# A change to a kernel

A Trainium2 kernel in raw Bass. Each change is traced through the code before it is run; then its result is given, and at the end why.

## The inputs

From the reference program:

~~~python
kernel_name = 'mk_perceiver_d2_seqx_r8_1d320a'
~~~

The reference program's inputs, by name, type and shape:

~~~text
x: float32 [64, 64, 128]
ctx_1024: float32 [64, 128, 128]
mask_BxS2_bf1: bool [64, 128]
L0_xattn_Wq: float32 [128, 128]
L0_xattn_bq: float32 [128]
L0_xattn_Wk: float32 [128, 128]
L0_xattn_bk: float32 [128]
L0_xattn_Wv: float32 [128, 128]
L0_xattn_bv: float32 [128]
L0_xattn_Wo: float32 [128, 128]
L0_xattn_bo: float32 [128]
L0_attn_Wqkv: float32 [128, 384]
L0_attn_bqkv: float32 [384]
L0_attn_Wg: float32 [128, 341]
L0_attn_bg: float32 [341]
L0_attn_Wu: float32 [128, 341]
L0_attn_bu: float32 [341]
L0_attn_Wd: float32 [341, 128]
L0_attn_bd: float32 [128]
L0_attn_g1: float32 [128]
L0_attn_b1: float32 [128]
L0_attn_g2: float32 [128]
L0_attn_b2: float32 [128]
L0_ffn_gate_w: float32 [16, 128]
L0_ffn_w_gate_up: float32 [16, 128, 128]
L0_ffn_w_down: float32 [16, 64, 128]
L0_ffn_shared_w_gate: float32 [352, 128]
L0_ffn_shared_w_up: float32 [352, 128]
L0_ffn_shared_w_down: float32 [128, 352]
L0_ffn_shared_gate_w: float32 [1, 128]
L1_xattn_Wq: float32 [128, 128]
L1_xattn_bq: float32 [128]
L1_xattn_Wk: float32 [128, 128]
L1_xattn_bk: float32 [128]
L1_xattn_Wv: float32 [128, 128]
L1_xattn_bv: float32 [128]
L1_xattn_Wo: float32 [128, 128]
L1_xattn_bo: float32 [128]
L1_ffn_Wg: float32 [128, 8]
L1_ffn_Ws1: float32 [128, 256]
L1_ffn_Ws3: float32 [128, 256]
L1_ffn_Ws2: float32 [256, 128]
L1_ffn_We1: float32 [8, 128, 256]
L1_ffn_We3: float32 [8, 128, 256]
L1_ffn_We2: float32 [8, 256, 128]
~~~

## The kernel

This version passes the check below. Parts that the changes do not touch are left out, as marked.

~~~python
from contextlib import ExitStack, contextmanager
import numpy as np
import concourse.bass as bass
from concourse import mybir
F32 = mybir.dt.float32
F32R = mybir.dt.float32r
BF16 = mybir.dt.bfloat16
U8 = mybir.dt.uint8
ALU = mybir.AluOpType
ACT = mybir.ActivationFunctionType
AX = mybir.AxisListType
P = 128
B, S, D = 64, 64, 128
SK = 128
H, DH = 16, 8
T = B * S // P
CH = 512
NC = B * S // CH
TPC = CH // P
G, J = 4, 4
# ... lines 21 to 24 left out
def head_constants():
    sel = np.zeros((P, G, 4, P), np.float32)
    for g in range(G):
        for which, blocks in enumerate(((0, 1), (2, 3), (0, 2), (1, 3))):
            for r in blocks:
# ... lines 30 to 35 left out
    for row in range(P):
        mask4[row, row % W32 // DH] = 1.0
    return sel.reshape(P, -1), selm.reshape(64, -1), mask4
def spread_constants(experts_of_block):
    m = np.zeros((P, len(experts_of_block), P), np.float32)
    for f, row in enumerate(experts_of_block):
        for col, e in enumerate(row):
# ... lines 43 to 49 stand in the diff
def after(eng, sem, count):
    if not isinstance(count, int) or count > 0:
        eng.wait_ge(sem, count)
def in_pairs(eng, n, step, peel=1):
    for p in range(peel):
        step(2 * p, 0)
        step(2 * p + 1, 1)
# ... lines 57 to 70 left out
def span(start, n):
    return slice(start, start + n) if isinstance(start, int) else bass.ds(start, n)
def cols(ap, at, n):
# ... lines 74 to 77 left out
def f32(ap):
    return ap.bitcast(F32)
class Mem:
    def __init__(self, nc, stack, name):
        self.nc, self.stack, self.name, self.sems = nc, stack, name, []
    def sb(self, name, shape, dt=F32):
        return self.stack.enter_context(self.nc.sbuf_tensor(f"{self.name}_{name}", shape, dt))
    def ps(self, name, shape, dt=F32):
        return self.stack.enter_context(self.nc.psum_tensor(f"{self.name}_{name}", shape, dt))
    def sem(self, name):
        s = self.nc.alloc_semaphore(f"{self.name}_{name}")
        self.sems.append(s)
        return s
# ... lines 91 to 97 left out
def layernorm(nc, name, src, eps, ident, xnT=None, nat=None, gain=None, shift=None, add_to=None):
    with phase(nc, name) as m:
# ... lines 100 to 107 left out
        stats_done, aggr_done = m.sem("stats_done"), m.sem("aggr_done")
        power_set, ve_ready, rstd_ready = m.sem("power_set"), m.sem("ve_ready"), m.sem("rstd_ready")
        shifts_ready, normed, scaled, xn_ready = (m.sem("shifts_ready"), m.sem("normed"), m.sem("scaled"),
                                                  m.sem("xn_ready"))
        turned, added = m.sem("turned"), m.sem("added")
# ... lines 113 to 116 left out
        with nc.Block() as block:
            @block.vector
            def _(dve):
                def shift_of(k):
                    dve.wait_ge(rstd_ready, k + 1)
                    dve.scalar_tensor_tensor(out=shifts[:, tiles(k)], in0=meanvar[:, tiles(k), 0], scalar=-1.0,
                                             in1=rstd[:, tiles(k)], op0=ALU.mult, op1=ALU.mult).then_inc(shifts_ready, 1)
                def scale(k):
                    dve.wait_ge(normed, k + 1)
                    dve.tensor_tensor(xn(k), xn(k), cols(gain[:, :], 1, TPC), ALU.mult).then_inc(scaled, 1)
# ... lines 127 to 132 left out
                def evacuate(k):
                    dve.wait_ge(turned, k + 1)
# ... lines 135 to 175 left out
            if xnT is not None:
                @block.tensor
                def _(pe):
                    for k in range(NC):
# ... lines 180 to 182 left out
                        op.then_inc(turned, 1)
def load(nc, name, pairs):
    with phase(nc, name) as m:
        loaded = m.sem("loaded")
        with nc.Block() as block:
            @block.sync
            def _(sp):
                for dst, src in pairs[0::2]:
                    sp.dma_start(dst, src).then_inc(loaded, 16)
                sp.wait_ge(loaded, 16 * len(pairs))
            @block.scalar
            def _(act):
                for dst, src in pairs[1::2]:
                    act.dma_start(dst, src).then_inc(loaded, 16)
def transpose_all(nc, name, jobs, ident):
    with phase(nc, name) as m:
        bank = m.ps("bank", [P, 2, TPC, P])
        turned, evacuated = m.sem("turned"), m.sem("evacuated")
        groups = [jobs[i:i + TPC] for i in range(0, len(jobs), TPC)]
        with nc.Block() as block:
            @block.tensor
            def _(pe):
                for n, group in enumerate(groups):
# ... lines 206 to 209 left out
                    op.then_inc(turned, 1)
            @block.vector
            def _(dve):
                for n, group in enumerate(groups):
                    dve.wait_ge(turned, n + 1)
                    for i, (dst, src) in enumerate(group):
                        p, q = src.shape
                        dve.tensor_copy(dst, bank[0:q, n % 2, i, 0:p]).then_inc(evacuated, 1)
def split(nc, name, jobs):
    with phase(nc, name) as m:
        hi_done = m.sem("hi_done")
        with nc.Block() as block:
            @block.vector
            def _(dve):
                for n, (hi, lo, a) in enumerate(jobs):
                    dve.tensor_copy(hi, a).then_inc(hi_done, 1)
                for n, (hi, lo, a) in enumerate(jobs):
                    if lo is not None:
                        dve.wait_ge(hi_done, n + 1)
                        dve.tensor_tensor(lo, a, f32(hi), ALU.subtract)
def keys_values(nc, name, ctx, Kh, Kl, V, WkT, WvT, bk, bv_all, ident, mask=None):
    n = B * SK // CH
    per = CH // SK
    with phase(nc, name) as m:
        ctx_nat = m.sb("ctx_nat", [P, 2, per, D])
        ctxT = m.sb("ctxT", [P, 2, CH])
        keep = m.sb("keep", [P, 2, CH], U8)
        y = m.sb("y", [P, 2, CH])
        bank_t, bank_k, bank_v = m.ps("bank_t", [P, 2, CH]), m.ps("bank_k", [P, 2, CH]), m.ps("bank_v", [P, 2, CH])
# ... lines 239 to 262 stand in the diff
                    op.then_inc(turned, 1)
                def chunk(c, par):
                    if not (isinstance(c, int) and c + 1 >= n):
                        turn(c + 1, 1 - par)
                    pe.wait_ge(ctxT_ready, c + 1)
                    after(pe, y_ready, c - 1)
                    pe.matmul(bank_k[:, par, :], WkT[:, :], ctxT[:, par, :], start=True, stop=True).then_inc(k_done, 1)
                    after(pe, v_stored, c - 1)
                    for i in range(per):
# ... lines 272 to 274 left out
                turn(0, 0)
                in_pairs(pe, n, chunk)
            @block.scalar
            def _(act):
                def chunk(c, par):
                    act.wait_ge(turned, c + 1)
                    after(act, v_done, c - 1)
# ... lines 282 to 290 stand in the diff
            def _(dve):
                def chunk(c, par):
                    dve.wait_ge(k_done, c + 1)
# ... lines 294 to 300 stand in the diff
                        dve.tensor_scalar(y[:, par, :], bank_k[:, par, :], bk[:, 0:1], None, ALU.add).then_inc(y_ready, 1)
                    dve.wait_ge(v_done, c + 1)
                    dve.tensor_tensor(V[:, span(c * per, per), :],
                                      bank_v[:, par, :].rearrange("p (i d) -> p i d", d=D),
                                      cols(bv_all[:, :], 1, per), ALU.add).then_inc(v_stored, 1)
                    if not (isinstance(c, int) and c == 0):
                        low(c - 1, 1 - par)
                def low(c, par):
                    dve.wait_ge(hi_ready, c + 1)
                    dve.tensor_tensor(Kl[:, span(c * CH, CH)], y[:, par, :], f32(Kh[:, span(c * CH, CH)]),
                                      ALU.subtract).then_inc(lo_ready, 1)
                in_pairs(dve, n, chunk)
                low(n - 1, 1)
def half(c, par):
    return (c - par) // 2 + 1
def queries(nc, name, xnT, Qh, Ql, WqT, bq):
    with phase(nc, name) as m:
        bank = m.ps("bank", [P, 2, CH])
        y = m.sb("y", [P, 2, CH])
        q_done, y_ready, hi_ready, lo_ready = m.sem("q_done"), m.sem("y_ready"), m.sem("hi_ready"), m.sem("lo_ready")
        with nc.Block() as block:
# ... lines 322 to 329 left out
            def _(act):
                def chunk(k, par):
                    act.wait_ge(q_done, k + 1)
                    after(act, lo_ready, k - 1)
                    act.activation(y[:, par, :], bank[:, par, :], ACT.Identity, bias=bq[:, 0:1]).then_inc(y_ready, 1)
                in_pairs(act, NC, chunk)
            @block.vector
            def _(dve):
                def chunk(k, par):
                    dve.wait_ge(y_ready, k + 1)
                    dve.tensor_copy(Qh[:, span(k * CH, CH)], y[:, par, :]).then_inc(hi_ready, 1)
                    dve.wait_ge(hi_ready, k + 1)
                    dve.tensor_tensor(Ql[:, span(k * CH, CH)], y[:, par, :], f32(Qh[:, span(k * CH, CH)]),
                                      ALU.subtract).then_inc(lo_ready, 1)
                in_pairs(dve, NC, chunk)
def attention(nc, name, Kh, Kl, V, Qh, Ql, AT, con, nk, scale, den_eps=None, mask=None, mask_bias=None):
# ... lines 346 to 350 left out
    ident, sel, selm, mask4 = con["ident"], con["sel"], con["selm"], con["mask4"]
    with phase(nc, name) as m:
# ... lines 353 to 365 left out
        ps_o = m.ps("ps_o", [P, 2, J, S])
        ps_t = m.ps("ps_t", [P, P])
        k_done, q_done, k_copied, q_copied = m.sem("k_done"), m.sem("q_done"), m.sem("k_copied"), m.sem("q_copied")
        mp_done, mx_done, mneg_ready = m.sem("mp_done"), m.sem("mx_done"), m.sem("mneg_ready")
        mt_done, mt_hi, mt_ready = m.sem("mt_done"), m.sem("mt_hi"), m.sem("mt_ready")
        st_done, addm_done, exp_done = m.sem("st_done"), m.sem("addm_done"), m.sem("exp_done")
        pv_done, own_ready, summed = m.sem("pv_done"), m.sem("own_ready"), m.sem("summed")
        eps_added, inverted, at_ready = m.sem("eps_added"), m.sem("inverted"), m.sem("at_ready")
        v_copied, set_up = m.sem("v_copied"), m.sem("set_up")
        if mask is not None:
# ... lines 376 to 378 left out
            mask_in, mrow_ready = [m.sem("mask_in0"), m.sem("mask_in1")], m.sem("mrow_ready")
# ... lines 380 to 387 left out
        with nc.Block() as block:
            @block.tensor
            def _(pe):
# ... lines 391 to 420 left out
                def unit(u, i, e):
                    pe.wait_ge(mneg_ready, u + 1)
                    pe.transpose(ps_t[:, :], mneg[:, i % 2, :], ident[:, :]).then_inc(mt_done, 1)
# ... lines 424 to 456 left out
                pe.wait_ge(set_up, 3 if own else 4 if mask is not None else 2)
# ... lines 458 to 465 left out
            def _(act):
# ... lines 467 to 471 left out
                def spread(u, i, e):
# ... lines 473 to 478 left out
                def load_mask(u, i):
                    after(act, mrow_ready, u - 1)
                    act.dma_start(mrow8[:, i % 2], mask[span(u, 1), :]).then_inc(mask_in[i % 2], 16)
                def unit(u, i, e):
# ... lines 483 to 490 left out
                    if mask_bias is not None:
                        act.activation(out, src, ACT.Exp, scale=scale, bias=mask_bias[:, span(u, 1)]).then_inc(exp_done, 1)
# ... lines 493 to 529 left out
            def _(dve):
                def mask_row(u, i):
                    dve.wait_ge(mask_in[i % 2], half(u, i % 2) * 16)
                    after(dve, mp_done, u - 1)
                    dve.tensor_scalar(mrow[0:1, i % 2], mrow8[:, i % 2], -MASKED_UNSCALED, MASKED_UNSCALED,
                                      ALU.mult, ALU.add).then_inc(mrow_ready, 1)
# ... lines 536 to 538 left out
                def negate(u, i):
                    dve.wait_ge(mx_done, u + 1)
                    after(dve, mt_done, u - 1)
                    dve.tensor_scalar(mneg[:, i % 2, 0:64].rearrange("p (a b) -> p a b", a=2)[:, :, 0:PAIRS],
                                      cols(mx[:, i % 2], 1, 2), -1.0, None, ALU.mult).then_inc(mneg_ready, 1)
                def minus_max_hi(u, i):
                    dve.wait_ge(mt_done, u + 1)
                    after(dve, addm_done, u - 1)
                    dve.tensor_copy(mt2[:, i % 2], ps_t[0:64, :]).then_inc(mt_hi, 1)
# ... lines 548 to 592 left out
                dve.wait_ge(set_up, 4 if mask is not None else 2)
# ... lines 594 to 605 left out
def project_add(nc, name, AT, x, ident, WT=None, bias=None):
    with phase(nc, name) as m:
        bank, bank_t = m.ps("bank", [P, 2, CH]), m.ps("bank_t", [P, 2, TPC, D])
        y = m.sb("y", [P, 2, CH])
        projected, y_ready, turned, added = m.sem("projected"), m.sem("y_ready"), m.sem("turned"), m.sem("added")
        with nc.Block() as block:
            @block.tensor
            def _(pe):
                def chunk(k, par):
# ... lines 615 to 618 left out
                    pe.wait_ge(y_ready, k + 1)
# ... lines 620 to 622 left out
                    op.then_inc(turned, 1)
                in_pairs(pe, NC, chunk)
            @block.scalar
            def _(act):
                def chunk(k, par):
                    after(act, turned, k - 1)
                    if WT is not None:
                        act.wait_ge(projected, k + 1)
                        act.activation(y[:, par, :], bank[:, par, :], ACT.Identity, bias=bias[:, 0:1]).then_inc(y_ready, 1)
                    else:
                        act.activation(y[:, par, :], AT[:, span(k * CH, CH)], ACT.Copy).then_inc(y_ready, 1)
                in_pairs(act, NC, chunk)
            @block.vector
            def _(dve):
                def chunk(k, par):
                    dve.wait_ge(turned, k + 1)
# ... lines 639 to 641 left out
def route(nc, name, xnT, gateT, E, combT, ident, sigmoid_gate, shared_gate):
    EX = E + 1 if shared_gate else E
    LOW, HIT = -3.0e38, 3.2e38
    with phase(nc, name) as m:
# ... lines 646 to 657 left out
        logits_done, lT_ready, turned, L_ready = m.sem("logits_done"), m.sem("lT_ready"), m.sem("turned"), m.sem("L_ready")
        step, act_step, best_done, marked_done = m.sem("step"), m.sem("act_step"), m.sem("best_done"), m.sem("marked_done")
        prepared, comb_ready, c_turned, c_hi, c_lo = (m.sem("prepared"), m.sem("comb_ready"), m.sem("c_turned"),
                                                      m.sem("c_hi"), m.sem("c_lo"))
        with nc.Block() as block:
# ... lines 663 to 668 left out
            def _(pe):
                def chunk(k, par):
# ... lines 671 to 677 left out
                    op.then_inc(turned, 1)
# ... lines 679 to 686 left out
            def _(act):
                def chunk(k, par):
                    act.wait_ge(logits_done, k + 1)
                    after(act, turned, k - 1)
                    act.activation(lT[:, par, :], bank[:, par, :], ACT.Copy).then_inc(lT_ready, 1)
                in_pairs(act, NC, chunk)
                if sigmoid_gate:
                    act.wait_ge(L_ready, NC)
# ... lines 695 to 701 left out
            def _(dve):
# ... lines 703 to 708 left out
                def chunk(k, par):
                    dve.wait_ge(turned, k + 1)
                    dve.tensor_copy(L[:, span(k * TPC, TPC), :], bank_t[:, par, :, 0:EX]).then_inc(L_ready, 1)
                in_pairs(dve, NC, chunk)
                dve.wait_ge(L_ready, NC)
# ... lines 714 to 742 left out
                chain(dve.scalar_tensor_tensor(out=marked[:, :, 0:E], in0=marked[:, :, 0:E], scalar=HIT,
                                               in1=numerators, op0=ALU.is_equal, op1=ALU.mult))
                chained()
                for at in (0, 32):
                    dve.tensor_tensor(C[:, :, at:at + E], marked[:, :, 0:E], den[:, :, 0:1].broadcast_to([P, T, E]),
                                      ALU.mult).then_inc(comb_ready, 1)
# ... lines 749 to 753 left out
                    dve.tensor_copy(C[:, :, 0:64].rearrange("p t (a e) -> p t a e", a=2)[:, :, :, E:EX],
                                    cols(e1[:, :, E:EX], 2, 2)).then_inc(comb_ready, 1)
                for k in range(NC):
                    dve.wait_ge(c_turned, k + 1)
                    out = combT[:, span(k * CH, CH)]
                    dve.tensor_copy(out, bank_c[:, k % 2, :]).then_inc(c_hi, 1)
                    dve.wait_ge(c_hi, k + 1)
# ... lines 761 to 785 stand in the diff
                        pe.wait_ge(x_ready, k + 1)
                    after(pe, sg_ready, n - 1)
                    for w, xs, start in ((gh, Xh, True), (gl, Xh, False), (gh, Xl, False)):
                        op = pe.matmul(ps_g[0:r, b, :], w, xs[:, par, :], start=start, stop=not start and xs is Xl)
                    op.then_inc(g_done, 1)
                    after(pe, hm_ready, n - 1)
# ... lines 792 to 832 stand in the diff
                        if bg is None:
                            op = act.activation(sg[0:r, b, :], ps_g[0:r, b, :], ACT.Silu)
# ... lines 835 to 851 stand in the diff
                def halves(k, par):
                    after(dve, u_done, (k - 1) * F)
                    src = xnT[:, span(k * CH, CH)]
# ... lines 855 to 891 stand in the diff
                    dve.scalar_tensor_tensor(out=xs, in0=ps_t[:, :, :], scalar=out_scale, in1=xs,
# ... lines 893 to 898 stand in the diff
        tT = m.sb("tT", [P, 2, P])
        qa, qb, qe, qp = (m.sb(s, [P, 2, P]) for s in ("qa", "qb", "qe", "qp"))
        kv = m.sb("kv", [P, 2, 2 * D + 1])
        ka, ke, kp = (m.sb(s, [P, 2, D]) for s in ("ka", "ke", "kp"))
        state = m.sb("state", [P, 2, 2, D + 1])
        den = m.sb("den", [P, 2, 1])
        ps_q, ps_kv = m.ps("ps_q", [P, 2, 512]), m.ps("ps_kv", [P, 2, 512])
        ps_s, ps_n = m.ps("ps_s", [P, 2, 512]), m.ps("ps_n", [P, 2, 512])
        set_up, tT_ready, qkv_done = m.sem("set_up"), m.sem("tT_ready"), m.sem("qkv_done")
        q_min, q_max, kv_read, k_min = m.sem("q_min"), m.sem("q_max"), m.sem("kv_read"), m.sem("k_min")
        exp_done, features, state_done = m.sem("exp_done"), m.sem("features"), m.sem("state_done")
        state_ready, num_done, den_step, x1_ready = (m.sem("state_ready"), m.sem("num_done"), m.sem("den_step"),
                                                     m.sem("x1_ready"))
        with nc.Block() as block:
            @block.gpsimd
            def _(pool):
                pool.memset(kv[:, :, 2 * D:], 1.0).then_inc(set_up, 1)
                def tile(t, par):
                    after(pool, qkv_done, t - 1)
                    pool.wait_ge(set_up, 1)
                    pool.tensor_copy(tT[:, par, :], xnT[:, span(t * P, P)]).then_inc(tT_ready, 1)
                in_pairs(pool, T, tile)
            @block.tensor
            def _(pe):
# ... lines 923 to 928 left out
                def tile(t, par):
# ... lines 930 to 933 left out
                    for s in range(2):
                        rows = slice(S * s, S * s + S)
# ... lines 936 to 947 left out
            def _(act):
                def tile(t, par):
# ... lines 950 to 956 left out
                    act.activation(state[:, par, :, :], ps_s[:, :, 0:D + 1], ACT.Copy).then_inc(state_ready, 1)
                in_pairs(act, T, tile)
            @block.vector
            def _(dve):
# ... lines 961 to 978 left out
                def divide(t, par):
# ... lines 980 to 984 left out
                    dve.scalar_tensor_tensor(out=x1[:, t, :], in0=ps_n[:, par, 0:D], scalar=den[:, par, 0:1],
                                             in1=xn[:, t, :], op0=ALU.mult, op1=ALU.add).then_inc(x1_ready, 1)
# ... lines 987 to 994 left out
def centre(nc, name, xnT, hi, lo):
    with phase(nc, name) as m:
        mean = m.sb("mean", [P, B])
        y = m.sb("y", [P, 2, CH])
        per = CH // S
        step, summed, y_ready, hi_ready, lo_ready = (m.sem("step"), m.sem("summed"), m.sem("y_ready"),
                                                     m.sem("hi_ready"), m.sem("lo_ready"))
        with nc.Block() as block:
            @block.vector
            def _(dve):
# ... lines 1005 to 1008 left out
                dve.wait_ge(summed, NC)
                dve.tensor_scalar(mean[:, :], mean[:, :], 1.0 / S, None, ALU.mult).then_inc(step, 1)
                dve.wait_ge(step, 1)
                for k in range(NC):
                    after(dve, lo_ready, k - 1)
                    yk = y[:, k % 2, :]
                    dve.tensor_tensor(yk.rearrange("p (b s) -> p b s", s=S),
                                      xnT[:, span(k * CH, CH)].rearrange("p (b s) -> p b s", s=S),
                                      cols(mean[:, span(k * per, per)], 2, S), ALU.subtract).then_inc(y_ready, 1)
                    dve.wait_ge(y_ready, k + 1)
                    dve.tensor_copy(hi[:, span(k * CH, CH)], yk).then_inc(hi_ready, 1)
# ... lines 1020 to 1022 left out
def store(nc, name, out, x):
    with phase(nc, name) as m:
        stored = m.sem("stored")
        with nc.Block() as block:
            @block.sync
            def _(sp):
                for k in range(NC):
                    sp.dma_start(out[:, span(k * TPC, TPC), :], x[:, span(k * TPC, TPC), :]).then_inc(stored, 16)
                sp.wait_ge(stored, 16 * NC)
def cross_attention(nc, tag, a, x, con, attn_eps, den_eps, mask=None):
    with ExitStack() as stack:
        def sb(name, shape, dt=F32):
            return stack.enter_context(nc.sbuf_tensor(f"{tag}_{name}", shape, dt))
        WT = {w: sb(f"{w}T", [P, D]) for w in ("Wq", "Wk", "Wv", "Wo")}
        bq, bk, bo, bv_all = sb("bq", [P, 1]), sb("bk", [P, 1]), sb("bo", [P, 1]), sb("bv_all", [P, D])
        mask_bias = sb("mask_bias", [P, B]) if mask is not None else None
        with ExitStack() as early:
            raw = early.enter_context(nc.sbuf_tensor(f"{tag}_raw", [P, 4, D], F32))
            jobs = [(raw[:, i, :], a[f"{tag}_{w}"]) for i, w in enumerate(WT)]
# ... lines 1042 to 1044 left out
            if mask is not None:
                keep8 = early.enter_context(nc.sbuf_tensor(f"{tag}_keep8", [B, SK], U8))
                keep = early.enter_context(nc.sbuf_tensor(f"{tag}_keep", [B, SK], F32))
                jobs += [(keep8[:, :], mask)]
                turns += [(mask_bias[:, :], keep[:, :])]
            load(nc, f"{tag}_load", jobs)
            if mask is not None:
                elementwise(nc, f"{tag}_keep_bias", lambda dve: dve.tensor_scalar(
                    keep[:, :], keep8[:, :], -MASKED, MASKED, ALU.mult, ALU.add))
            transpose_all(nc, f"{tag}_turn", turns, con["ident"])
        xnT = sb("xnT", [P, B * S])
        layernorm(nc, f"{tag}_ln", x, 1e-5, con["ident"], xnT=xnT)
        Kh, Kl = sb("Kh", [P, B * SK], F32R), sb("Kl", [P, B * SK], F32R)
        V = sb("V", [P, B, D])
        keys_values(nc, f"{tag}_kv", a["ctx_1024"], Kh, Kl, V, WT["Wk"], WT["Wv"], bk, bv_all, con["ident"], mask)
        Qh, Ql = sb("Qh", [P, B * S], F32R), sb("Ql", [P, B * S], F32R)
        queries(nc, f"{tag}_q", xnT, Qh, Ql, WT["Wq"], bq)
        attention(nc, f"{tag}_att", Kh, Kl, V, Qh, Ql, xnT, con, SK, float(DH) ** -0.5, den_eps, mask, mask_bias)
        project_add(nc, f"{tag}_out", xnT, x, con["ident"], WT["Wo"], bo)
# ... lines 1064 to 1066 left out
        def _(dve):
            op(dve)
def linear_block(nc, a, x, con):
    pre = "L0_attn_"
    with ExitStack() as stack:
        def sb(name, shape, dt=F32):
            return stack.enter_context(nc.sbuf_tensor(f"la_{name}", shape, dt))
# ... lines 1074 to 1079 stand in the diff
        vecs = {n: sb(n, [P, D]) for n in ("g1", "b1", "g2", "b2")}
        jobs = [(Wqkv[:, :], a[pre + "Wqkv"]), (Wg[:, :], a[pre + "Wg"]), (Wu[:, :], a[pre + "Wu"]),
                (bq[:, :], a[pre + "bqkv"][0:D].unsqueeze(1)),
                (bkv_all[:, :], a[pre + "bqkv"][D:3 * D].unsqueeze(0).broadcast_to([P, 2 * D])),
                (bd[:, :], a[pre + "bd"].unsqueeze(1))]
        for i, r in enumerate(rows):
            at = slice(P * i, P * i + r)
            jobs += [(Wd[0:r, i, :], a[pre + "Wd"][at, :]), (bg[0:r, i:i + 1], a[pre + "bg"][at].unsqueeze(1)),
# ... lines 1088 to 1094 stand in the diff
        layernorm(nc, "la_ln1", x1, 1e-5, con["ident"], xnT=xnT, nat=xn, gain=vecs["g1"], shift=vecs["b1"])
# ... lines 1096 to 1102 stand in the diff
def moe0(nc, a, x, con):
    pre = "L0_ffn_"
    NB = L0_E * L0_F // P
    rows = [P, P, L0_SHARED - 2 * P]
    with ExitStack() as stack:
# ... lines 1108 to 1128 stand in the diff
            for i, r in enumerate(rows):
                at = slice(P * i, P * i + r)
                jobs += [(raw[0:r, i, 0, :], a[pre + "shared_w_gate"][at, :]),
                         (raw[0:r, i, 1, :], a[pre + "shared_w_up"][at, :])]
            elementwise(nc, "m0_zero", lambda dve: dve.memset(gates[:, :], 0.0))
            load(nc, "m0_load", jobs)
            turns = [(gateT[:, :], gates[:, :])]
            for i, r in enumerate(rows):
                at = slice(P * i, P * i + r)
                turns += [(shT[:, 0, at], raw[0:r, i, 0, :]), (shT[:, 1, at], raw[0:r, i, 1, :]),
                          (wd[0:r, NB + i, :], rawd[:, at])]
            transpose_all(nc, "m0_turn", turns, con["ident"])
            pick = wgu[:, :, :].rearrange("p (b e) (s f) -> p s b e f", e=2, s=2)
            jobs = []
            for b in range(NB):
                for s, (hi, lo) in enumerate(((gh, gl), (uh, ul))):
                    jobs.append((hi[:, b, :].rearrange("p (e f) -> p e f", e=2),
                                 lo[:, b, :].rearrange("p (e f) -> p e f", e=2), pick[:, s, b]))
            for s, (hi, lo) in enumerate(((gh, gl), (uh, ul))):
# ... lines 1148 to 1160 stand in the diff
    FB = L1_F // P
    NB = L1_E * FB
    with ExitStack() as stack:
# ... lines 1164 to 1176 stand in the diff
                v = raw[:, :, :].rearrange("p (e b) r -> p e (b r)", b=FB)
                jobs += [(v[:, 0:L1_E, :], a[pre + we].rearrange("e d f -> d e f")), (v[:, L1_E, :], a[pre + ws])]
            jobs += [(wd[:, 0:NB, :], a[pre + "We2"].rearrange("e f d -> (e f) d").rearrange("(b r) d -> r b d", r=P)),
                     (wd[:, NB:, :], a[pre + "Ws2"].rearrange("(b r) d -> r b d", r=P))]
# ... lines 1181 to 1193 stand in the diff
        def sb(name, shape, dt=F32):
            return stack.enter_context(nc.sbuf_tensor(f"sa_{name}", shape, dt))
        xn, xnT, AT = sb("xn", [P, T, D]), sb("xnT", [P, B * S]), sb("AT", [P, B * S])
        hi, lo = sb("hi", [P, B * S], F32R), sb("lo", [P, B * S], F32R)
        layernorm(nc, "sa_ln", x, 1e-5, con["ident"], xnT=xnT, nat=xn)
        centre(nc, "sa_centre", xnT, hi, lo)
        attention(nc, "sa_att", hi, lo, xn, hi, lo, AT, con, S, 1.0)
        project_add(nc, "sa_out", AT, x, con["ident"])
STAGES = 6
def perceiver_kernel(nc, a, out, stages=STAGES):
    x_dram = a["x"].rearrange("b s d -> (b s) d").rearrange("(t p) d -> p t d", p=P)
    out_dram = out.rearrange("b s d -> (b s) d").rearrange("(t p) d -> p t d", p=P)
    with ExitStack() as stack:
        def sb(name, shape, dt=F32):
            return stack.enter_context(nc.sbuf_tensor(name, shape, dt))
        x = sb("x", [P, T, D])
        ident = sb("ident", [P, P])
        mask4 = sb("mask4", [P, J])
        sel, selm = sb("sel", [P, G, 4, P], F32R), sb("selm", [64, PAIRS, P], BF16)
        with nc.sbuf_tensor("sel_raw", [P, G * 4 * P], F32) as sel_raw, \
                nc.sbuf_tensor("selm_raw", [64, PAIRS * P], F32) as selm_raw:
            load(nc, "first", [(x[:, :, :], x_dram), (ident[:, :], a["c_ident"]), (mask4[:, :], a["c_mask4"]),
                               (sel_raw[:, :], a["c_sel"]), (selm_raw[:, :], a["c_selm"])])
            split(nc, "sels", [(sel[:, :, :, :].rearrange("p a b c -> p (a b c)"), None, sel_raw[:, :]),
# ... lines 1218 to 1258 left out
~~~

## The check

Each version is built for the chip and then run in the instruction-level simulator with its race detector on. The run must end, and the outputs must be finite and agree with the reference within bounds. A version can fail by a data race, a semaphore race, a deadlock, NaN or inf, wrong values, a read of memory that it has not written, or a refusal by the build. The simulator fills memory that was never written with NaN and refuses most reads of bytes that still belong to an earlier tile.

## Change 1, to the kernel above

~~~diff
--- before.py
+++ after.py
@@ -43,7 +43,7 @@
             m[e, f, col] = m[32 + e, f, col] = 1.0
     return m.reshape(P, -1)
 L0_E, L0_F, L0_SHARED = 16, 64, 352
-L0_SPREAD = [[2 * f] * 64 + [2 * f + 1] * 64 for f in range(8)] + [[16] * P] * 3
+L0_SPREAD = [[2 * f] * 64 + [2 * f + 1] * 64 for f in range(8)] + [[16] * P]
 L1_E, L1_F = 8, 256
 L1_SPREAD = [[e] * P for e in range(8)]
 L0_H = 341
@@ -239,24 +239,19 @@
         ctx_in = [m.sem("ctx_in0"), m.sem("ctx_in1")]
         turned, ctxT_ready, k_done, v_done = m.sem("turned"), m.sem("ctxT_ready"), m.sem("k_done"), m.sem("v_done")
         y_ready, hi_ready, lo_ready, v_stored = m.sem("y_ready"), m.sem("hi_ready"), m.sem("lo_ready"), m.sem("v_stored")
-        loads = 2 if mask is not None else 1
+        keep_in = [m.sem("keep_in0"), m.sem("keep_in1")]
         with nc.Block() as block:
             @block.sync
             def _(sp):
                 def chunk(c, par):
                     after(sp, turned, c - 1)
-                    if mask is not None:
-                        after(sp, y_ready, c - 1)
                     sp.dma_start(ctx_nat[:, par], ctx[span(c * per, per), :, :].rearrange("b k d -> k b d"))\
                       .then_inc(ctx_in[par], 16)
-                    if mask is not None:
-                        rows = mask[span(c * per, per), :].rearrange("b k -> (b k)").unsqueeze(0)
-                        sp.dma_start(keep[:, par], rows.broadcast_to([P, CH])).then_inc(ctx_in[par], 16)
                 in_pairs(sp, n, chunk)
             @block.tensor
             def _(pe):
                 def turn(c, par):
-                    pe.wait_ge(ctx_in[par], half(c, par) * 16 * loads)
+                    pe.wait_ge(ctx_in[par], half(c, par) * 16)
                     after(pe, ctxT_ready, c - 1)
                     for i in range(per):
                         op = pe.transpose(bank_t[:, par, P * i:P * i + P], ctx_nat[:, par, i, :], ident[:, :])
@@ -282,9 +277,17 @@
                     act.activation(ctxT[:, par, :], bank_t[:, par, :], ACT.Copy).then_inc(ctxT_ready, 1)
                     if not (isinstance(c, int) and c == 0):
                         high(c - 1, 1 - par)
+                    if mask is not None and not (isinstance(c, int) and c + 1 >= n):
+                        load_keep(c + 1, 1 - par)
+                def load_keep(c, par):
+                    after(act, y_ready, c - 1)
+                    rows = mask[span(c * per, per), :].rearrange("b k -> (b k)").unsqueeze(0)
+                    act.dma_start(keep[:, par], rows.broadcast_to([P, CH])).then_inc(keep_in[par], 16)
                 def high(c, par):
                     act.wait_ge(y_ready, c + 1)
                     act.activation(Kh[:, span(c * CH, CH)], y[:, par, :], ACT.Copy).then_inc(hi_ready, 1)
+                if mask is not None:
+                    load_keep(0, 0)
                 in_pairs(act, n, chunk)
                 high(n - 1, 1)
             @block.vector
@@ -294,7 +297,7 @@
                     after(dve, hi_ready, c - 1)
                     after(dve, lo_ready, c - 1)
                     if mask is not None:
-                        dve.wait_ge(ctx_in[par], half(c, par) * 16 * loads)
+                        dve.wait_ge(keep_in[par], half(c, par) * 16)
                         dve.scalar_tensor_tensor(out=y[:, par, :], in0=bank_k[:, par, :], scalar=bk[:, 0:1],
                                                  in1=keep[:, par, :], op0=ALU.add, op1=ALU.mult).then_inc(y_ready, 1)
                     else:
@@ -761,25 +764,32 @@
                     dve.tensor_tensor(out[32:64], bank_c[32:64, k % 2, :], f32(out)[32:64], ALU.subtract).then_inc(c_lo, 1)
 def gated_ffn(nc, name, xnT, blocks, x, ident, combT=None, out_bias=None, out_scale=1.0):
     F = len(blocks)
-    weighted = [f for f in range(F) if blocks[f][6] is not None]
-    NW = len(weighted)
+    weighted = [f for f in range(F) if blocks[f][7] is not None]
+    makers = [f for f in weighted if f == 0 or blocks[f][7] is not blocks[f - 1][7]]
+    NM = len(makers)
     with phase(nc, name) as m:
         Xh, Xl = m.sb("Xh", [P, 2, CH], F32R), m.sb("Xl", [P, 2, CH], F32R)
         sg, hm, h = m.sb("sg", [P, 2, CH]), m.sb("hm", [P, 2, CH]), m.sb("h", [P, 2, CH])
-        y = m.sb("y", [P, 2, CH])
+        Hh, Hl = m.sb("Hh", [P, 2, CH], F32R), m.sb("Hl", [P, 2, CH], F32R)
+        y = m.sb("y", [P, CH])
         ps_g, ps_u, ps_w = m.ps("ps_g", [P, 2, CH]), m.ps("ps_u", [P, 2, CH]), m.ps("ps_w", [P, CH])
         ps_o, ps_t = m.ps("ps_o", [P, 2, CH]), m.ps("ps_t", [P, TPC, D])
         xh_ready, x_ready = m.sem("xh_ready"), m.sem("x_ready")
         g_done, u_done, w_done, down_done = m.sem("g_done"), m.sem("u_done"), m.sem("w_done"), m.sem("down_done")
         sg_ready, hm_ready, h_ready = m.sem("sg_ready"), m.sem("hm_ready"), m.sem("h_ready")
+        h_hi, h_lo = m.sem("h_hi"), m.sem("h_lo")
         y_ready, turned, added = m.sem("y_ready"), m.sem("turned"), m.sem("added")
         def slot(f, par):
             return (par * F + f) % 2
+        def before(k, par, f, lag):
+            if f >= lag:
+                return k, par, f - lag
+            return None if isinstance(k, int) and k == 0 else (k - 1, 1 - par, f - lag + F)
         with nc.Block() as block:
             @block.tensor
             def _(pe):
                 def gates(k, par, f):
-                    gh, gl, uh, ul, _, r, spread, _, _ = blocks[f]
+                    gh, gl, uh, ul, _, _, r, _, _, _ = blocks[f]
                     b = slot(f, par)
                     n = k * F + f
                     if f == 0:
@@ -792,41 +802,48 @@
                     for w, xs, start in ((uh, Xh, True), (ul, Xh, False), (uh, Xl, False)):
                         op = pe.matmul(ps_u[0:r, b, :], w, xs[:, par, :], start=start, stop=not start and xs is Xl)
                     op.then_inc(u_done, 1)
-                    if spread is not None:
-                        if f == weighted[0]:
-                            after(pe, h_ready, (k - 1) * F + weighted[-1] + 1)
-                        else:
-                            after(pe, h_ready, n)
-                        pe.matmul(ps_w[0:r, :], spread[:, 0:r], combT[:, span(k * CH, CH)], start=True, stop=True)\
-                          .then_inc(w_done, 1)
+                def weights(k, f):
+                    if f == makers[0]:
+                        after(pe, h_ready, (k - 1) * F + weighted[-1] + 1)
+                    else:
+                        after(pe, h_ready, k * F + f)
+                    pe.matmul(ps_w[:, :], blocks[f][7], combT[:, span(k * CH, CH)], start=True, stop=True)\
+                      .then_inc(w_done, 1)
                 def down(k, par, f):
-                    _, _, _, _, wd, r, _, _, _ = blocks[f]
+                    _, _, _, _, dh, dl, r, _, _, _ = blocks[f]
+                    b = slot(f, par)
                     if f == 0:
                         after(pe, y_ready, k - 1)
-                    pe.wait_ge(h_ready, k * F + f + 1)
-                    pe.matmul(ps_o[:, par, :], wd, h[0:r, slot(f, par), :], start=f == 0, stop=f == F - 1)\
+                    pe.wait_ge(h_lo, k * F + f + 1)
+                    pe.matmul(ps_o[:, par, :], dh, Hh[0:r, b, :], start=f == 0, stop=False)
+                    pe.matmul(ps_o[:, par, :], dl, Hh[0:r, b, :], start=False, stop=False)
+                    pe.matmul(ps_o[:, par, :], dh, Hl[0:r, b, :], start=False, stop=f == F - 1)\
                       .then_inc(down_done, 1)
-                def turn(k, par):
+                def turn(k):
                     pe.wait_ge(y_ready, k + 1)
                     after(pe, added, k)
                     for i in range(TPC):
-                        op = pe.transpose(ps_t[:, i, :], y[:, par, P * i:P * i + P], ident[:, :])
+                        op = pe.transpose(ps_t[:, i, :], y[:, P * i:P * i + P], ident[:, :])
                     op.then_inc(turned, 1)
                 def chunk(k, par):
                     for f in range(F):
                         gates(k, par, f)
-                        if f > 0:
-                            down(k, par, f - 1)
-                        if f == 1 and not (isinstance(k, int) and k == 0):
-                            turn(k - 1, 1 - par)
-                    down(k, par, F - 1)
+                        old = before(k, par, f, 2)
+                        if old is not None:
+                            down(*old)
+                        if f in makers:
+                            weights(k, f)
+                        if f == 2 and not (isinstance(k, int) and k == 0):
+                            turn(k - 1)
                 in_pairs(pe, NC, chunk)
-                turn(NC - 1, 1)
+                down(NC - 1, 1, F - 2)
+                down(NC - 1, 1, F - 1)
+                turn(NC - 1)
             @block.scalar
             def _(act):
                 def chunk(k, par):
                     for f in range(F):
-                        r, bg = blocks[f][5], blocks[f][7]
+                        r, bg = blocks[f][6], blocks[f][8]
                         b = slot(f, par)
                         act.wait_ge(g_done, k * F + f + 1)
                         after(act, hm_ready, k * F + f - 1)
@@ -835,17 +852,26 @@
                         else:
                             op = act.activation(sg[0:r, b, :], ps_g[0:r, b, :], ACT.Silu, bias=bg)
                         op.then_inc(sg_ready, 1)
-                        if f == 0 and not (isinstance(k, int) and k == 0):
+                        old = before(k, par, f, 1)
+                        if old is not None:
+                            high(*old)
+                        if f == 1 and not (isinstance(k, int) and k == 0):
                             finish(k - 1, 1 - par)
+                def high(k, par, f):
+                    r, b, n = blocks[f][6], slot(f, par), k * F + f
+                    act.wait_ge(h_ready, n + 1)
+                    after(act, down_done, n - 1)
+                    act.activation(Hh[0:r, b, :], h[0:r, b, :], ACT.Copy).then_inc(h_hi, 1)
                 def finish(k, par):
                     act.wait_ge(down_done, (k + 1) * F)
-                    after(act, turned, k - 1)
+                    after(act, turned, k)
                     if out_bias is None:
-                        op = act.activation(y[:, par, :], ps_o[:, par, :], ACT.Copy)
+                        op = act.activation(y[:, :], ps_o[:, par, :], ACT.Copy)
                     else:
-                        op = act.activation(y[:, par, :], ps_o[:, par, :], ACT.Identity, bias=out_bias[:, 0:1])
+                        op = act.activation(y[:, :], ps_o[:, par, :], ACT.Identity, bias=out_bias[:, 0:1])
                     op.then_inc(y_ready, 1)
                 in_pairs(act, NC, chunk)
+                high(NC - 1, 1, F - 1)
                 finish(NC - 1, 1)
             @block.vector
             def _(dve):
@@ -855,37 +881,39 @@
                     dve.tensor_copy(Xh[:, par, :], src).then_inc(xh_ready, 1)
                     dve.wait_ge(xh_ready, k + 1)
                     dve.tensor_tensor(Xl[:, par, :], src, f32(Xh[:, par, :]), ALU.subtract).then_inc(x_ready, 1)
-                def weight(k, par, f):
-                    r, b, n = blocks[f][5], slot(f, par), k * F + f
-                    dve.wait_ge(hm_ready, n + 1)
-                    if blocks[f][6] is not None:
-                        dve.wait_ge(w_done, k * NW + weighted.index(f) + 1)
-                        after(dve, down_done, n - 1)
-                        dve.tensor_tensor(h[0:r, b, :], hm[0:r, b, :], ps_w[0:r, :], ALU.mult).then_inc(h_ready, 1)
+                def low(k, par, f):
+                    r, b, n = blocks[f][6], slot(f, par), k * F + f
+                    dve.wait_ge(h_hi, n + 1)
+                    after(dve, down_done, n - 1)
+                    dve.tensor_tensor(Hl[0:r, b, :], h[0:r, b, :], f32(Hh[0:r, b, :]), ALU.subtract).then_inc(h_lo, 1)
                 def chunk(k, par):
                     for f in range(F):
-                        r, bu, b, n = blocks[f][5], blocks[f][8], slot(f, par), k * F + f
+                        r, bu, b, n = blocks[f][6], blocks[f][9], slot(f, par), k * F + f
+                        old = before(k, par, f, 1)
+                        plain = blocks[f][7] is None
                         dve.wait_ge(sg_ready, n + 1)
                         dve.wait_ge(u_done, n + 1)
-                        plain = blocks[f][6] is None
-                        if plain:
-                            after(dve, down_done, n - 1)
-                        dst = (h if plain else hm)[0:r, b, :]
+                        after(dve, h_lo, n - 1)
+                        dst = h[0:r, b, :] if plain else hm[0:r, b, :]
                         if bu is None:
                             op = dve.tensor_tensor(dst, sg[0:r, b, :], ps_u[0:r, b, :], ALU.mult)
                         else:
                             op = dve.scalar_tensor_tensor(out=dst, in0=ps_u[0:r, b, :], scalar=bu,
                                                           in1=sg[0:r, b, :], op0=ALU.add, op1=ALU.mult)
                         op.then_inc(hm_ready, 1)
+                        if old is not None:
+                            low(*old)
+                        dve.wait_ge(hm_ready, n + 1)
                         if plain:
-                            dve.wait_ge(hm_ready, n + 1)
                             dve.sem_inc(h_ready, 1)
                         else:
-                            weight(k, par, f)
+                            made = sum(mk <= f for mk in makers)
+                            dve.wait_ge(w_done, k * NM + made)
+                            dve.tensor_tensor(h[0:r, b, :], hm[0:r, b, :], ps_w[0:r, :], ALU.mult).then_inc(h_ready, 1)
+                        if f == 0 and not (isinstance(k, int) and k + 1 >= NC):
+                            halves(k + 1, 1 - par)
                         if f == 2 and not (isinstance(k, int) and k == 0):
                             add(k - 1)
-                    if not (isinstance(k, int) and k + 1 >= NC):
-                        halves(k + 1, 1 - par)
                 def add(k):
                     dve.wait_ge(turned, k + 1)
                     xs = x[:, span(k * TPC, TPC), :]
@@ -893,6 +921,7 @@
                                              op0=ALU.mult, op1=ALU.add).then_inc(added, 1)
                 halves(0, 0)
                 in_pairs(dve, NC, chunk)
+                low(NC - 1, 1, F - 1)
                 add(NC - 1)
 def linear_attention(nc, name, xn, xnT, x1, Wq, Wkv, bq, bkv_all):
     with phase(nc, name) as m:
@@ -1074,6 +1103,7 @@
         rows = [P, P, L0_H - 2 * P]
         Wqkv = sb("Wqkv", [P, 3 * D])
         Wg, Wu, Wd = sb("Wg", [P, L0_H]), sb("Wu", [P, L0_H]), sb("Wd", [P, 3, D])
+        dh, dl = sb("dh", [P, 3, D], F32R), sb("dl", [P, 3, D], F32R)
         gh, gl, uh, ul = (sb(n, [P, L0_H], F32R) for n in ("gh", "gl", "uh", "ul"))
         bq, bkv_all = sb("bq", [P, 1]), sb("bkv_all", [P, 2 * D])
         bg, bu, bd = sb("bg", [P, 3]), sb("bu", [P, 3]), sb("bd", [P, 1])
@@ -1088,7 +1118,8 @@
                      (bu[0:r, i:i + 1], a[pre + "bu"][at].unsqueeze(1))]
         jobs += [(v[:, :], a[pre + n].unsqueeze(0).broadcast_to([P, D])) for n, v in vecs.items()]
         load(nc, "la_load", jobs)
-        split(nc, "la_split", [(gh[:, :], gl[:, :], Wg[:, :]), (uh[:, :], ul[:, :], Wu[:, :])])
+        split(nc, "la_split", [(gh[:, :], gl[:, :], Wg[:, :]), (uh[:, :], ul[:, :], Wu[:, :])] +
+              [(dh[0:r, i, :], dl[0:r, i, :], Wd[0:r, i, :]) for i, r in enumerate(rows)])
         xn, xnT, x1 = sb("xn", [P, T, D]), sb("xnT", [P, B * S]), sb("x1", [P, T, D])
         layernorm(nc, "la_ln", x, 1e-5, con["ident"], xnT=xnT, nat=xn)
         linear_attention(nc, "la_att", xn, xnT, x1, Wqkv[:, 0:D], Wqkv[:, D:3 * D], bq, bkv_all)
@@ -1096,7 +1127,7 @@
         blocks = []
         for i, r in enumerate(rows):
             at = slice(P * i, P * i + r)
-            blocks.append((gh[:, at], gl[:, at], uh[:, at], ul[:, at], Wd[0:r, i, :], r, None,
+            blocks.append((gh[:, at], gl[:, at], uh[:, at], ul[:, at], dh[0:r, i, :], dl[0:r, i, :], r, None,
                            bg[0:r, i:i + 1], bu[0:r, i:i + 1]))
         gated_ffn(nc, "la_ffn", xnT, blocks, xn, con["ident"], out_bias=bd)
         layernorm(nc, "la_ln2", xn, 1e-5, con["ident"], gain=vecs["g2"], shift=vecs["b2"], add_to=x)
@@ -1108,21 +1139,21 @@
         def sb(name, shape, dt=F32):
             return stack.enter_context(nc.sbuf_tensor(f"m0_{name}", shape, dt))
         gh, gl, uh, ul = (sb(n, [P, NB + 3, P], F32R) for n in ("gh", "gl", "uh", "ul"))
-        wd = sb("wd", [P, NB + 3, D])
+        dh, dl = sb("dh", [P, NB + 3, D], F32R), sb("dl", [P, NB + 3, D], F32R)
         gateT = sb("gateT", [P, P])
         spread = sb("spread", [P, len(L0_SPREAD), P], F32R)
         with ExitStack() as early:
             def eb(name, shape, dt=F32):
                 return early.enter_context(nc.sbuf_tensor(f"m0_{name}", shape, dt))
             wgu = eb("wgu", [P, L0_E, 2 * L0_F])
+            wd = eb("wd", [P, NB + 3, D])
             raw = eb("raw", [P, 3, 2, D])
             rawd = eb("rawd", [P, L0_SHARED])
             shT = eb("shT", [P, 2, 3 * P])
             gates = eb("gates", [P, D])
             spread_raw = eb("spread_raw", [P, len(L0_SPREAD) * P])
             jobs = [(wgu[:, :, :], a[pre + "w_gate_up"].rearrange("e d f -> d e f")),
-                    (wd[:, 0:NB, :], a[pre + "w_down"].rearrange("(b e) f d -> (e f) b d", e=2)
-                     if False else a[pre + "w_down"].rearrange("e f d -> (e f) d").rearrange("(b r) d -> r b d", r=P)),
+                    (wd[:, 0:NB, :], a[pre + "w_down"].rearrange("e f d -> (e f) d").rearrange("(b r) d -> r b d", r=P)),
                     (rawd[:, :], a[pre + "shared_w_down"]),
                     (gates[0:L0_E, :], a[pre + "gate_w"]), (gates[L0_E:L0_E + 1, :], a[pre + "shared_gate_w"]),
                     (spread_raw[:, :], a["c_spread0"])]
@@ -1148,13 +1179,16 @@
                 flat = [v[:, NB:, :].rearrange("p b r -> p (b r)")[:, 0:L0_SHARED] for v in (hi, lo)]
                 jobs.append((flat[0], flat[1], shT[:, s, 0:L0_SHARED]))
             jobs.append((spread[:, :, :].rearrange("p b r -> p (b r)"), None, spread_raw[:, :]))
+            jobs += [(dh[:, 0:NB, :], dl[:, 0:NB, :], wd[:, 0:NB, :])]
+            jobs += [(dh[0:r, NB + i, :], dl[0:r, NB + i, :], wd[0:r, NB + i, :]) for i, r in enumerate(rows)]
             split(nc, "m0_split", jobs)
         xnT = sb("xnT", [P, B * S])
         combT = sb("combT", [P, B * S], F32R)
         layernorm(nc, "m0_ln", x, 1e-5, con["ident"], xnT=xnT)
         route(nc, "m0_route", xnT, gateT, L0_E, combT, con["ident"], False, True)
-        blocks = [(gh[:, f, 0:r], gl[:, f, 0:r], uh[:, f, 0:r], ul[:, f, 0:r], wd[0:r, f, :], r, spread[:, f, :],
-                   None, None) for f, r in enumerate([P] * NB + rows)]
+        spreads = [spread[:, f, :] for f in range(NB + 1)]
+        blocks = [(gh[:, f, 0:r], gl[:, f, 0:r], uh[:, f, 0:r], ul[:, f, 0:r], dh[0:r, f, :], dl[0:r, f, :], r,
+                   spreads[min(f, NB)], None, None) for f, r in enumerate([P] * NB + rows)]
         gated_ffn(nc, "m0_ffn", xnT, blocks, x, con["ident"], combT=combT)
 def moe1(nc, a, x, con):
     pre = "L1_ffn_"
@@ -1164,13 +1198,14 @@
         def sb(name, shape, dt=F32):
             return stack.enter_context(nc.sbuf_tensor(f"m1_{name}", shape, dt))
         gh, gl, uh, ul = (sb(n, [P, NB + FB, P], F32R) for n in ("gh", "gl", "uh", "ul"))
-        wd = sb("wd", [P, NB + FB, D])
+        dh, dl = sb("dh", [P, NB + FB, D], F32R), sb("dl", [P, NB + FB, D], F32R)
         gateT = sb("gateT", [P, P])
         spread = sb("spread", [P, L1_E, P], F32R)
         with ExitStack() as early:
             def eb(name, shape, dt=F32):
                 return early.enter_context(nc.sbuf_tensor(f"m1_{name}", shape, dt))
             raw_g, raw_u = eb("raw_g", [P, NB + FB, P]), eb("raw_u", [P, NB + FB, P])
+            wd = eb("wd", [P, NB + FB, D])
             spread_raw = eb("spread_raw", [P, L1_E * P])
             jobs = [(gateT[:, 0:L1_E], a[pre + "Wg"]), (spread_raw[:, :], a["c_spread1"])]
             for raw, we, ws in ((raw_g, "We1", "Ws1"), (raw_u, "We3", "Ws3")):
@@ -1181,13 +1216,15 @@
             elementwise(nc, "m1_zero", lambda dve: dve.memset(gateT[:, :], 0.0))
             load(nc, "m1_load", jobs)
             split(nc, "m1_split", [(gh[:, :, :], gl[:, :, :], raw_g[:, :, :]), (uh[:, :, :], ul[:, :, :], raw_u[:, :, :]),
+                                   (dh[:, :, :], dl[:, :, :], wd[:, :, :]),
                                    (spread[:, :, :].rearrange("p b r -> p (b r)"), None, spread_raw[:, :])])
         xnT = sb("xnT", [P, B * S])
         combT = sb("combT", [P, B * S], F32R)
         layernorm(nc, "m1_ln", x, 1e-5, con["ident"], xnT=xnT)
         route(nc, "m1_route", xnT, gateT, L1_E, combT, con["ident"], True, False)
-        blocks = [(gh[:, f, :], gl[:, f, :], uh[:, f, :], ul[:, f, :], wd[:, f, :], P,
-                   spread[:, f // FB, :] if f < NB else None, None, None) for f in range(NB + FB)]
+        spreads = [spread[:, e, :] for e in range(L1_E)] + [None]
+        blocks = [(gh[:, f, :], gl[:, f, :], uh[:, f, :], ul[:, f, :], dh[:, f, :], dl[:, f, :], P,
+                   spreads[f // FB], None, None) for f in range(NB + FB)]
         gated_ffn(nc, "m1_ffn", xnT, blocks, x, con["ident"], combT=combT, out_scale=1.0 / 3.0)
 def self_attention(nc, x, con):
     with ExitStack() as stack:
~~~

### Trace

1. Hunks in order.
   - `L0_SPREAD` shrinks from 11 to 9 entries.
   - `keys_values`: the mask load moves from sync to scalar, with new `keep_in[2]`.
   - `gated_ffn`: block tuples grow to 10 fields and `makers`/`NM` appear. `Hh`, `Hl`, `h_hi`, `h_lo` and `before` are new, and `y` becomes single.
   - PE: `weights` is split out, `down` does three matmuls at lag 2, and `turn` moves to f == 2.
   - ACT: `high` at lag 1, `finish` at f == 1.
   - DVE: `low` at lag 1, `halves` at f == 0.
   - Callers: `dh`/`dl` are added, `wd` moves into the early scope in both MoEs, and spread APs are shared through `spreads`.

2. `keep` buffer. n = 64·128/512 = 16. ACT issues `load_keep(0, 0)`, then `load_keep(c + 1, 1 - par)` in each chunk.
   - Load 2 waits `y_ready` >= 1, so chunk 0 has read `keep[:, 0]`. Load 3 waits for 2. The last, load 15, waits for 14.
   - DVE at c = 2 waits `keep_in[0]` >= half(2,0)·16 = 32, which is both even loads in full. Load 4 is issued only after `y_ready` >= 3, so no later DMA on that semaphore can fill a partial count. The Trainium skill's DMA page warns of exactly that sharing.
   - Cycle? ACT in chunk c has already waited `y_ready` >= c in `high(c - 1, ...)`, so `load_keep` adds no new blocking. DVE's chunk c needs a load issued one ACT chunk earlier.
   - sync lost its `y_ready` wait, which guarded only `keep`. `ctx_nat` still has `after(sp, turned, c - 1)`, and PE's wait without `loads` matches one 16 per load.

3. Tuples. The order is gh, gl, uh, ul, dh, dl, r, spread, bg, bu. `gates` and `down` unpack ten; indices 6, 7, 8 and 9 match in ACT and DVE, and all three callers supply ten.

4. Makers. The `is not` test needs shared objects.
   - moe0: NB = 8, `spreads` has 9 entries, and blocks 8, 9, 10 all take `spreads[8]`. Makers are 0..8, NM = 9, F = 11.
   - moe1: `spreads[f // 2]`, with 16 and 17 giving `spreads[8]` = None. Makers are 0, 2, ..., 14, NM = 8, F = 18.
   - linear: no makers, F = 3, and `weights` is never called.
   - `spread` holds 9 blocks, so index 8 is in range. The construction of `c_spread0` is left out.

5. `ps_w`. Does a reused bank get overwritten early?
   - moe1 f = 0 and f = 1 read it. `weights(k, 2)` waits `h_ready` >= 18k + 2, which is after both.
   - For the next chunk's f = 0 the wait is 18(k-1) + 16, after block 15.
   - moe0 blocks 9 and 10 wait `w_done` >= 9k + 9, and the next write waits 11k counted from the new k. Safe.
   - The matmul is now full width, covering every `[0:r]` read.

6. `h` and `hm` slots. `slot` equals n % 2 for F = 3, 11 and 18 (k = 1, f = 0 with F = 11 gives slot 1; n = 11).
   - The hm op n waits `h_lo` >= n-1, so `low(n-2)` has finished. It waited `h_hi`, hence `high(n-2)` has read `h`, and `h_ready` came before it, hence the h op n-2 has read `hm`. This covers plain and weighted writes.
   - The weighted h op n follows `hm_ready` >= n+1 and writes the same slot under the same cover.

7. `Hh` and `Hl`.
   - `high(n)` waits `h_ready` >= n+1 and `down_done` >= n-1, so down(n-2) is complete. That one waited `h_lo` >= n-1, so `low(n-2)` has read `Hh`.
   - `low(n)` waits `h_hi` >= n+1 and the same `down_done`. `down(n)` waits `h_lo` >= n+1.
   - The single increment sits on the third matmul. The skill's TensorE page states matmuls complete in program order, so it covers all three reads.

8. Does `h_ready` mix engine and sequencer increments badly? In moe1, block 15 increments on completion and block 16 by `dve.sem_inc`. Between them stand `low(15)`, which waits `h_hi` >= n (n being block 16's number) and therefore `h_ready` >= n, and the `hm_ready` wait. The plain increment cannot overtake.

9. Deadlock trace at trip n.
   - PE: gates(n) (`sg_ready` and `hm_ready` >= n-1), down(n-2) (`h_lo` n-1, from DVE trip n-1), then weights(n) (`h_ready` n, from DVE trip n-1).
   - ACT: sg(n), then high(n-1), needing `h_ready` n and down(n-3) from PE trip n-1.
   - DVE: hm(n), then low(n-1) needing high(n-1) of ACT trip n, then the h op needing weights(n). No edge points forward.
   - First trips: k = 0 with f = 0, 1 gives `before` = None for lag 2; f = 2 runs down(0).
   - Chunk 1 of linear: f = 0 runs down (0, 0, 1), f = 1 runs down (0, 0, 2), ACT's `finish(0)` waits 3 and fires, f = 2 runs down(1, 1, 0) then `turn(0)`, and DVE's f = 2 waits `turned` >= 1.
   - `turn(0)` needs nothing from that add.
   - Last: PE drains F-2 and F-1 then turn(7), ACT runs high(7, F-1) and `finish(7)`, DVE runs low(7, F-1) and `add(7)`. Each count meets its total; 8 chunks of 18 give 144.

10. `y`, `ps_o`, `ps_t`.
   - `finish(k)` waits `turned` >= k, so the single `y` has been read by turn(k-1).
   - `down(k, par, 0)` waits `y_ready` >= k-1, so `ps_o[par]` has been evacuated by finish(k-2). `turn(k)` waits `added` >= k.
   - Banks: 2 + 2 + 1 + 2 + 1 = 8 of 2 KiB. That fills PSUM exactly, unchanged.

11. `halves(k + 1, 1 - par)` now runs at f == 0 with `after(dve, u_done, k * F)`. The target slot was last used in chunk k-1, whose gates bring `u_done` to kF. Each gates(...) ends with the u group, so the g reads are covered. No wait on the current chunk arises, and `x_ready` for k+1 comes earlier than before.

12. Operands and weights.
   - `dh`, `dl`, `Hh`, `Hl` are all F32R, produced by tensor_copy, an ACT Copy or a subtract, as for `Kh`/`Kl`. Numerically dh·Hh + dl·Hh + dh·Hl drops only lo·lo.
   - Linear's last block has r = 341 - 256 = 85 and moe0's has 96; both matmul operands start at partition 0 with equal K. Nothing in the Trainium skill speaks of a row-count rule for fp32r.
   - moe0 `wd` columns NB+i are written only in rows 0:r by the turns, and the split reads `[0:r]`. moe1 fills `wd` by two loads.
   - The split finishes inside `early`, before `xnT` may reuse the bytes.

13. Space. In moe1's FFN: weights 36 + 18 + 4.5, `xnT` and `combT` 32, scratch 30, and about 27 common KiB, near 148 KiB of about 208.

14. Weighing. The riskiest new access is the ACT rewrite of `Hh` while DVE's `low` and PE's `down` two blocks back may still read it. It is closed by `after(act, down_done, n - 1)` together with `pe.wait_ge(h_lo, ...)`. The residue is the 85-row fp32r contraction and the left-out lines. No fault follows from the printed code; the forecast is a pass.

Verdict before the run: it passes the check (chance of passing: 90 in 100).

### Result

The version passed the check.

## Why change 1 passed

A near version failed with a data race:

~~~text
RaceCondition: Single-core race (core 0)
WRITE(la_ffn_h) without proper synchronization with prior op READ(la_ffn_h) which is DVE instruction #1215, but this WRITE is only synchronized with DVE instructions through #1214.
Prior Instruction I-3919 : DVE TensorTensor wait:S[la_ffn_h_hi]>=1 out=[dt.float32r@la_ffn_Hl_set:[[1024, 128], [1, 512]]] in=[dt.float32@la_ffn_h_set:[[1024, 128], [1, 512]], dt.float32@la_ffn_Hh_set:[[1024, 128], [1, 512]]] op=AluOpType.subtract  update:S[la_ffn_h_lo]++1
[cut]
~~~

From that version to this one (the hunks that bear on the fault; 4 others are left out):

~~~diff
--- before.py
+++ after.py
@@ -890,5 +894,6 @@
                         dve.wait_ge(sg_ready, n + 1)
                         dve.wait_ge(u_done, n + 1)
-                        dst = h[0:r, b, :] if plain else hm[0:r, :]
+                        after(dve, h_lo, n - 1)
+                        dst = h[0:r, b, :] if plain else hm[0:r, b, :]
                         if bu is None:
                             op = dve.tensor_tensor(dst, sg[0:r, b, :], ps_u[0:r, b, :], ALU.mult)
~~~

The easiest place to break is the rewrite of `h` two blocks later. Before the change nothing on DVE read `h`; now `low` does, one trip late. In `la_ffn` all blocks are plain, so the first op writes `h[0:r, b, :]` directly. `after(dve, h_lo, n - 1)` keeps it right: block n reuses the slot of block n-2 only after `low(n-2)` has incremented `h_lo`.

The near version lacks that line. Its message names the read: a subtract with `wait:S[la_ffn_h_hi]>=1`, so low of block 0, DVE instruction #1215. The write is likely block 2's op on slot 0. Its waits, `sg_ready` and `u_done` at 3, do not lead to `h_lo`: `gates` runs before `down(0)` on PE. The last DVE wait, `hm_ready` >= 2, covers block 1's op, likely #1214, issued just before `low(0)`. That matches "only synchronized with DVE instructions through #1214".

The rule comes from the message: the checker demands a wait or an explicit drain even between a read and a later write on one engine, here DVE. The Trainium skill's Vector page measures same-engine read-after-write, not this write-after-read; the near version on a chip is not run.

For `keep`, the separate `keep_in[par]` counts and `after(act, y_ready, c - 1)` hold.

The trace in hindsight. The forecast was right. Step 6 decided it: "hm op n waits `h_lo` >= n-1, so `low(n-2)` has finished", and it says this covers plain writes, which is the pair the near version raced on. Recounted: `h_ready` 18k + 2 and 18(k-1) + 16, `w_done` 9k + 9, `down_done` >= n-1, 8 banks, 30 KiB of scratch, 8·18 = 144.

Step 14 names the `Hh` rewrite as riskiest; its closing is sound, but the near run broke at `h`. Step 13's common 27 KiB rests on `PAIRS`, whose definition is left out. The simulator pass settles step 12's doubt on the 85-row fp32r operand for the checker only; a chip is not run.

To carry over. When a pipelined change adds a delayed read of a double-buffered tile, check that the next writer of that slot has a wait from which that read's completion follows, or an explicit drain in between, even if both run on the same engine. Check separately the branch that writes the tile directly, as plain blocks do here.
